# A change to a kernel

A Trainium2 kernel in raw Bass. Each change is traced through the code before it is run; then its result is given, and at the end why.

## The inputs

The reference program's inputs, by name, type and shape:

~~~text
x: float32 [3125, 128]
src: int32 [103125]
dst: int32 [103125]
edge_attr_32: float32 [103125, 32]
edge_attr_64: float32 [103125, 64]
edge_weight: float32 [103125]
L0_gnn_weight: float32 [128, 128]
L0_gnn_bias: float32 [128]
L1_gnn_rad_w0: float32 [64, 256]
L1_gnn_rad_b0: float32 [256]
L1_gnn_rad_w1: float32 [256, 128]
L1_gnn_rad_b1: float32 [128]
L1_gnn_sph_w0: float32 [32, 256]
L1_gnn_sph_b0: float32 [256]
L1_gnn_sph_w1: float32 [256, 128]
L1_gnn_sph_b1: float32 [128]
L1_gnn_wq: float32 [128, 128]
L1_gnn_wk: float32 [128, 128]
L1_gnn_wv: float32 [128, 128]
~~~

## The kernel

This version passes the check below. Parts that the changes do not touch are left out, as marked.

~~~python
from contextlib import ExitStack
import concourse.bass as bass
from concourse import mybir
P = 128
WIN = 42
PARTS = 3
DIGITS = 64
TILES = 4
GE = P * TILES
HEADS, HD = 8, 16
RAD, SPH, HID = 64, 32, 256
EPS = 1e-5
# ... lines 13 to 17 left out
CHUNK = 4
LO = P
NARROW = 8
WIDE = 144
SPAN = 4
# ... lines 23 to 31 left out
class Step:
    def __init__(self, c, unroll=1, i=0, p=0, total=0):
        self.c, self.unroll, self.i, self.p, self.total = c, unroll, i, p, total
    @property
    def n(self):
        return self.i * self.unroll + self.c
    @property
    def tick(self):
        return self.p * self.total + self.n
    def before(self, k):
        return isinstance(self.n, int) and self.n < k
    def is_last(self, k=1):
        return isinstance(self.n, int) and self.n >= self.total - k
    def sub(self, r, j, total):
        return Step(self.c * r + j, self.unroll * r, self.i, self.p, total)
    def span(self, total):
        return Step((self.c + 1) // SPAN, max(1, self.unroll // SPAN), self.i, self.p, total)
    def slot(self, k):
        return self.c % k
    def round(self, k):
        per_pass = (self.total - self.slot(k) + k - 1) // k
        return self.p * per_pass + self.turn(k)
    def turn(self, k):
        return self.i * (self.unroll // k) + self.c // k
    def __add__(self, d):
        return Step(self.c + d, self.unroll, self.i, self.p, self.total)
    def __sub__(self, d):
        return self + (-d)
class MlpSemaphores:
    def __init__(self, sem, sems, w, ring):
# ... lines 62 to 67 left out
        self.s_w = sem(f"s_w_{w}")
        self.s_seed = sem(f"s_seed_{w}")
def run_steps(eng, total, step, p=0, unroll=UNROLL, last=LAST):
    turns = (total - FIRST - last) // unroll
    assert FIRST + turns * unroll + last == total and turns > 0
    for c in range(FIRST):
        step(Step(c, p=p, total=total))
    with eng.Fori(0, turns) as i:
        for j in range(unroll):
            step(Step(FIRST + j, unroll, i, p, total))
    for c in range(total - last, total):
        step(Step(c, p=p, total=total))
def at(eng, value):
# ... lines 81 to 83 left out
def build(nc, x, x_pad, src_idx, src_e, dst_e, dst_row, dst_first, cut_e, rad_t, sph_t, w_l0, b_l0, rad_w0, rad_b0,
          rad_w1, rad_b1, sph_w0, sph_b0, sph_w1, sph_b1, wq, wk, wv, out):
    N, D = x.shape
    NB = x_pad.shape[1]
    NP = NB * P
    G = dst_row.shape[0]
    COLS = G * TILES
    WINDOWS1, WINDOWS2 = NP // NARROW, -(-NP // WIN)
    QROWS = PARTS * WIN
    PAIRS = G // 2
    UNITS = (PAIRS + 1) // 2
    SPANS = (UNITS + 1) // SPAN
    COLS1 = UNITS * 2 * TILES
    DENSE = COLS - COLS1
    KEYS = NB * NARROW
    LEN, LEN1 = SPAN * 2 * TILES, FIRST * 2 * TILES
# ... lines 100 to 106 left out
    HI = NP // DIGITS
    with ExitStack() as ctx:
        def sb(name, shape, dt=F32):
            return ctx.enter_context(nc.sbuf_tensor(name, shape, dt))
        def sem(name):
            return ctx.enter_context(nc.semaphore(name))
# ... lines 113 to 117 left out
        w_d = nc.dram_tensor("w_d", (PAIRS * P, TILES * D), F32).ap()
        q_d = nc.dram_tensor("q_d", (NP + WIN, PARTS, D), BF16).ap()
        acc = sb("acc", [P, NP + WIDE])
        nodes = sb("nodes", [P, NB, D])
        arena = sb("arena", [P, RING2 * TILES * 2 * D])
        count = sb("count", [P, 2 * NB * WIDE])
        late = sb("late", [P, 3 * 2 * GE + GE])
        idx = sb("idx", [P, 4, 2 * TILES], I32)
        onehot = sb("onehot", [P, 2, 2 * TILES, WIN])
# ... lines 127 to 136 left out
        relrow0 = sb("relrow0", [PAIRS, 2, GE])
        relrow = sb("relrow", [PAIRS, 2, GE], BF16)
        base_f = sb("base_f", [P, PAIRS])
        base_i = sb("base_i", [1, PAIRS], I32)
# ... lines 141 to 146 left out
        span_f = sb("span_f", [1, SPANS])
        span_i = sb("span_i", [1, SPANS], I32)
# ... lines 149 to 155 left out
        iota_win = sb("iota_win", [P, WIN])
        iota_part = sb("iota_part", [P, 1])
        iota_row = sb("iota_row", [1, WIN, PARTS])
# ... lines 159 to 182 left out
        def part(tile, at, n):
            return tile[:, at:at + n], at + n
        def part_bf(tile, at, n):
            return tile[:, at:at + n // 2].bitcast(BF16), at + n // 2
        def part_i(tile, at, n):
            return tile[:, at:at + n].bitcast(I32), at + n
        prod, to = part(late, 0, 2 * TILES * D)
        prod = prod.rearrange("p (k f) -> p k f", k=2)
        msg, to = part(late, to, 2 * TILES * D)
        msg = msg.rearrange("p (k t f) -> p k t f", k=2, t=TILES)
# ... lines 193 to 201 left out
        dst_rowi = dst_rowi[0:PAIRS, :].rearrange("p (k e) -> p k e", k=2)
        base_bi, to = part_i(late, to, PAIRS)
        gath1, to = part(arena, 0, 4 * TILES * D)
        gath1 = gath1.rearrange("p (k f) -> p k f", k=4)
        xs_sb, to = part(arena, to, NB * D)
        xs_sb = xs_sb.rearrange("p (b f) -> p b f", b=NB)
        check, to = part(arena, to, COLS + 2 * DENSE)
        src_i, to = part_i(arena, to, COLS)
        dig_i, _ = part_i(arena, 0, 2 * COLS)
        dig_i = dig_i.rearrange("p (k e) -> p k e", k=2)
        hi_hot, to = part_bf(arena, 0, 4 * HI * DEG_COLS)
        hi_hot = hi_hot.rearrange("p (k t a) -> p k t a", k=4, t=DEG_COLS)
        lo_hot, to = part_bf(arena, 4 * TILES * D, 4 * DIGITS * DEG_COLS)
        lo_hot = lo_hot.rearrange("p (k t a) -> p k t a", k=4, t=DEG_COLS)
        dig, to = part_bf(acc, 0, 4 * DEG_STEPS * DEG_COLS)
        dig = dig.rearrange("p (j c k) -> p j c k", j=2, k=2)
        gath2 = arena[:, :].rearrange("p (k f) -> p k f", k=RING2)
        counts = count[:, :].rearrange("p (k h w) -> p k h w", k=2, h=NB)
        x_t, to = part(count, 0, 2 * CHUNK * P)
        x_t = x_t.rearrange("p (k f) -> p k f", k=2)
        q_rest, to = part(count, to, CHUNK * D)
        q_parts, to = part_bf(count, to, 4 * 3 * CHUNK * D)
        q_parts = q_parts.rearrange("p (k t f) -> p k t f", k=4, t=3)
        x_raw = hid[:, :, :, :].rearrange("p a b c -> p (a b c)")[:, 0:NB * D].rearrange("p (b f) -> p b f", b=NB)
        kv_out = arena[:, 0:4 * CHUNK * 2 * D].rearrange("p (c b f) -> p c b f", c=4, b=CHUNK)
        def blocks(c):
            return range(CHUNK * c, min(NB, CHUNK * (c + 1)))
        bank = [ctx.enter_context(nc.psum_tensor(f"bank{i}", [P, 512], F32)) for i in range(8)]
# ... lines 230 to 239 stand in the diff
        s_const = sem("s_const")
        s_part = sem("s_part")
        s_whi = sem("s_whi")
        s_pre = sem("s_pre")
        s_set = sem("s_set")
        s_viol = sem("s_viol")
        s_hot = sem("s_hot")
        s_degmm = sem("s_degmm")
        s_degp = sem("s_degp")
        s_xsa = sem("s_xsa")
        s_xs = sem("s_xs")
        s_b1 = sem("s_b1")
        s_bias = sem("s_bias")
        s_biasc = sem("s_biasc")
        s_pass1 = sem("s_pass1")
        s_fill = sem("s_fill")
        s_batch = sem("s_batch")
        s_count = sem("s_count")
        s_add = sem("s_add")
        s_span = sem("s_span")
        s_wide = sem("s_wide")
        s_zero = sem("s_zero")
        s_tile = sem("s_tile")
        s_idx1 = sems("s_idx1_", 4)
        s_gath1 = sems("s_gath1_", 4)
        s_hot1 = sem("s_hot1")
        s_sum1 = sem("s_sum1")
        s_acc1 = sem("s_acc1")
# ... lines 268 to 297 left out
        mlp1, mlp2 = MlpSemaphores(sem, sems, 1, 2), MlpSemaphores(sem, sems, 2, 3)
# ... lines 299 to 307 left out
        s_msg = sem("s_msg")
        s_sum2 = sem("s_sum2")
        s_acc2 = sem("s_acc2")
# ... lines 311 to 330 left out
        def groups2(s):
            return [s.sub(4, j, G) for j in range(4) if not s.is_last() or j < 2]
        def pairs2(s):
            return [s.sub(2, j, PAIRS) for j in range(2) if not s.is_last() or j < 1]
        def mlps2(s):
            return [s.sub(3, j, MLPS2) for j in range(3) if not s.is_last() or j < 1]
        @block.sync
        def _(sp):
# ... lines 339 to 350 left out
            def load_features(m, mlp, group):
                edge, k = at(sp, group.n * GE), m.slot(mlp.ring)
                if not m.before(mlp.ring):
                    sp.wait_ge(mlp.s_lo, (m - mlp.ring).tick + 1)
                sp.dma_start(xraw[:, k, 0, :], rad_t[:, ds(edge, GE)]).then_inc(mlp.s_x[k], 16)
                for j in range(2):
                    sp.dma_start(xraw[j * SPH:(j + 1) * SPH, k, 1, :], sph_t[:, ds(edge, GE)]).then_inc(mlp.s_x[k], 16)
            def load_idx(pair, s_idx, s_gath, ring):
                first = at(sp, pair.n * 2)
                if not pair.before(4):
                    for j in range(2):
                        old = (pair - 4).sub(2, j, 2 * pair.total)
                        sp.wait_ge(s_gath[old.slot(ring)], (old.turn(ring) + 1) * 16 * TILES)
                sp.dma_start(idx[:, pair.slot(4), :].rearrange("p (j t) -> p j t", j=2),
                             src_idx[:, ds(first, 2), :]).then_inc(s_idx[pair.slot(4)], 16)
            def store_weights(s):
                row = at(sp, s.n * P)
# ... lines 368 to 370 left out
            def sweep1(s):
                load_idx(s, s_idx1, s_gath1, 4)
                load_features(s, mlp1, s.sub(4, 0, G))
                if not s.before(3):
                    store_weights(s - 3)
                if s.is_last():
# ... lines 377 to 379 left out
            with sp.Fori(0, n_pass1) as p:
                steps1(sp, sweep1, p)
                sp.wait_ge(s_acc1, p * UNITS + UNITS)
# ... lines 383 to 388 left out
            for c in range(CHUNKS):
                n, rows = len(blocks(c)), slice(blocks(c)[0] * P, (blocks(c)[-1] + 1) * P)
                sp.wait_ge(s_projc, blocks(c)[-1] // 2 + 1)
                sp.dma_start(kv_d[rows, :].rearrange("(b p) f -> p b f", p=P),
                             kv_out[:, c % 4, 0:n, :]).then_inc(s_kvt[c % 4], 16)
                sp.wait_ge(s_lo, c + 1)
                for part in range(PARTS):
                    sp.dma_start(q_d[rows, part, :].rearrange("(b p) f -> p b f", p=P),
                                 q_parts[:, c % 4, part, 0:n * D].rearrange("p (b f) -> p b f", f=D)
                                 ).then_inc(s_qt[c % 4], 16)
                    if c == 1:
                        sp.dma_start(q_d[NP:NP + WIN, part, :],
                                     q_parts[0:WIN, 1, part, 0:D]).then_inc(s_qt[1], 16)
            def load_rows(pair):
                a, h = pair.slot(2), slice(2 * pair.slot(2), 2 * pair.slot(2) + 2)
                first = at(sp, pair.n * 2)
                if not pair.before(2):
                    sp.wait_ge(s_hott, (pair - 2).tick * 2 + 2)
                sp.dma_start(relrow_sb[:, h, :],
                             relrow_d[ds(first, 2), :].partition_broadcast(P)).then_inc(s_rr[a], 16)
                base = sp.value_load(base_i[0:1, ds(pair.n, 1)], min_val=0, max_val=NP - 1)
                if not pair.before(2):
                    sp.wait_ge(s_q, (pair - 2).tick * 2 + 2)
                first = at(sp, base * PARTS)
                sp.dma_start(qwin[0:QROWS, a, :],
                             q_d.rearrange("n t f -> (n t) f")[ds(first, QROWS), :]).then_inc(s_qw[a], 16)
            def load_weights(s):
                row = at(sp, s.n * P)
                if not s.before(2):
                    sp.wait_ge(s_qkw, (s - 2).sub(4, 0, G).tick + 1)
                sp.dma_start(w_sb[:, s.slot(2), :], w_d[ds(row, P), :]).then_inc(s_wload[s.slot(2)], 16)
            def sweep2(s):
                mlps, first = mlps2(s), s.sub(4, 0, G)
                if s.before(1):
                    for pair in pairs2(s):
                        load_idx(pair, s_idx2, s_gath2, RING2)
                    for j, m in enumerate(mlps):
                        load_features(m, mlp2, first + j + 1)
# ... lines 427 to 435 left out
                for j, pair in enumerate(pairs2(s)):
                    load_idx(pair, s_idx2, s_gath2, RING2)
                    load_rows(pair)
                    if j == 0:
                        load_features(mlps[0], mlp2, first + 1)
                        load_weights(s)
                        if not s.is_last():
                            load_features(mlps[1], mlp2, first + 2)
                    else:
                        load_features(mlps[2], mlp2, first + 3)
            with sp.Fori(0, n_pass2) as p:
                steps2(sp, sweep2, p)
                sp.wait_ge(s_acc2, p * PAIRS + PAIRS)
# ... lines 449 to 461 left out
        def _(pool):
            pool.iota(check[:, 0:KEYS], [[1, KEYS]], base=0, channel_multiplier=0,
# ... lines 464 to 467 left out
            pool.iota(iota_win[:, :], [[1, WIN]], base=0, channel_multiplier=0,
                      allow_small_or_imprecise_dtypes=True).then_inc(s_const, 1)
            pool.iota(iota_row[:, :, :], [[PARTS, WIN], [0, PARTS]], base=0, channel_multiplier=0,
# ... lines 471 to 476 left out
            pool.affine_select(out=ident[:, :], in_=ident[:, :], compare_op=ALU.not_equal, fill=1.0, base=0,
# ... lines 478 to 491 left out
            step(pool.tensor_tensor(rel[:, :].rearrange("p (g t) -> p g t", t=2 * TILES),
                                    dst_f[:, :].rearrange("p (g t) -> p g t", t=2 * TILES),
                                    base_f[:, :].unsqueeze(2).to_broadcast([P, PAIRS, 2 * TILES]), ALU.subtract))
# ... lines 495 to 511 left out
            assert 2 + whole == SPANS
            step_wait(v)
            step(pool.tensor_copy(check[:, 0:COLS], rel[:, :]))
            step(pool.tensor_scalar(check[:, COLS:COLS + DENSE], near[:, :], (WIN - 0.4) / NARROW, None, ALU.mult))
            v = step(pool.tensor_scalar(check[:, COLS + DENSE:COLS + 2 * DENSE], coff[:, :],
                                        (WIN - 0.4) / (WIDE - NARROW + 1), None, ALU.mult))
# ... lines 518 to 555 left out
            def sweep1(s):
                pool.wait_ge(s_idx1[s.slot(4)], s.round(4) * 16 + 16)
                for j in range(2):
                    if not s.before(2):
                        pool.wait_ge(s_sum1, (s - 2).tick + 1)
                    gather(s, j, s_idx1, s_gath1, gath1, xs_d, D)
            def sweep2(s):
                for pair in pairs2(s):
                    pool.wait_ge(s_idx2[pair.slot(4)], pair.round(4) * 16 + 16)
                    for j in range(2):
                        group = pair.sub(2, j, G)
                        if not group.before(RING2):
                            pool.wait_ge(s_msg, (group - RING2).tick + 1)
# ... lines 569 to 574 left out
            with pool.Fori(0, n_pass1) as p:
                steps1(pool, sweep1, p)
                pool.wait_ge(s_acc1, p * UNITS + UNITS)
                start_over(s_gath1, 2 * UNITS, s_again[0])
# ... lines 579 to 582 left out
            with pool.Fori(0, n_pass2) as p:
                steps2(pool, sweep2, p)
                pool.wait_ge(s_acc2, p * PAIRS + PAIRS)
                start_over(s_gath2, G, s_again[1])
        @block.scalar
        def _(act):
# ... lines 589 to 625 left out
            act.activation(b1_full[:, :], bank[4][:, 0:D], ACT.Copy).then_inc(s_biasc, 1)
            act.wait_ge(s_biasc, 1)
            def seed_bias(w_ps, mlp):
                act.activation(w_ps.rearrange("p (t f) -> p t f", t=TILES),
                               b1_full[:, :].unsqueeze(1).to_broadcast([P, TILES, D]), ACT.Copy).then_inc(mlp.s_seed, 1)
            def split_hi(s, mlp):
                k = s.slot(mlp.ring)
                act.wait_ge(mlp.s_x[k], (s.round(mlp.ring) + 1) * 48)
                if not s.before(2):
                    act.wait_ge(mlp.s_l1, ((s - 2).tick + 1) * 4)
                act.activation(xsplit[0:RAD, s.slot(2), :, :], xraw[:, k, :, :], ACT.Copy).then_inc(mlp.s_hi, 1)
            def silu(s, mlp):
                hid_ps = hid1_ps if mlp is mlp1 else hid2_ps
                for c in range(4):
                    act.wait_ge(mlp.s_l1, s.tick * 4 + c + 1)
                    if c == 0 and not s.before(2):
                        act.wait_ge(mlp.s_w, (s - 2).tick + 1)
                    act.activation(hid[:, s.slot(2), c, :], hid_ps[s.sub(4, c, 4 * s.total).slot(len(hid_ps))][:, :], ACT.Silu,
                                   bias=b0[:, c:c + 1]).then_inc(mlp.s_silu, 1)
            def activate(s, mlp):
                if s.before(1):
                    split_hi(s, mlp)
                    split_hi(s + 1, mlp)
                    silu(s, mlp)
                if not s.is_last(2):
                    split_hi(s + 2, mlp)
                if not s.is_last():
                    silu(s + 1, mlp)
            def sweep1(s):
                activate(s, mlp1)
                act.wait_ge(mlp1.s_w, s.tick + 1)
                if not s.before(2):
                    act.wait_ge(s_wstore[s.slot(2)], ((s - 2).round(2) + 1) * 16)
                act.activation(w_sb[:, s.slot(2), :], w1_ps[0][:, :], ACT.Copy).then_inc(s_wcopy, 1)
                if not s.is_last():
                    act.wait_ge(s_wcopy, s.tick + 1)
                    seed_bias(w1_ps[0][:, :], mlp1)
                if s.c % SPAN == SPAN - 1:
                    clear_counts(s.span(SPANS) - 1)
                if s.is_last():
                    clear_counts(s.span(SPANS))
# ... lines 667 to 670 left out
            with act.Fori(0, n_pass1) as p:
# ... lines 672 to 674 left out
                act.wait_ge(s_acc1, p * UNITS + UNITS)
# ... lines 676 to 684 left out
            def copy_transposes(c):
# ... lines 686 to 689 left out
                act.activation(x_t[:, c % 2, cols], bank[2 + c % 2][:, cols], ACT.Copy).then_inc(s_trc, 1)
            def q_hi(c):
# ... lines 692 to 695 left out
                act.activation(q_parts[:, c % 4, 0, cols], bank[4 + c % 2][:, cols], ACT.Copy).then_inc(s_hi, 1)
# ... lines 697 to 700 left out
            def copy_kv(c):
                if c >= 4:
                    act.wait_ge(s_kvt[c % 4], c // 4 * 16)
                for b in blocks(c)[::2]:
                    n = min(2, NB - b)
                    act.wait_ge(s_proj, b + n)
                    act.activation(kv_out[:, c % 4, b % CHUNK:b % CHUNK + n, :].rearrange("p b f -> p (b f)"),
                                   bank[6 + b // 2 % 2][:, 0:n * 2 * D], ACT.Copy).then_inc(s_projc, 1)
# ... lines 709 to 723 left out
            def sweep2(s):
                first = s.sub(4, 0, G)
                for j, m in enumerate(mlps2(s)):
                    activate(m, mlp2)
                    if not m.before(1) and not m.is_last():
                        group = first + (j or -1)
                        act.wait_ge(s_qkw, group.tick + 1)
                        seed_bias(w2_ps[(m - 1).slot(2)][:, :], mlp2)
            with act.Fori(0, n_pass2) as p:
                steps2(act, sweep2, p)
                act.wait_ge(s_acc2, p * PAIRS + PAIRS)
# ... lines 735 to 741 left out
        def _(pe):
            def count_src(s):
                b = s.slot(4)
                pe.wait_ge(s_hot, s.n + 1)
                for t in range(DEG_COLS):
                    half = t % 2 * DIGITS
                    mm = pe.matmul(bank[1][half:half + DIGITS, 0:HI], lo_hot[:, b, t, :], hi_hot[:, b, t, :],
                                   start=(isinstance(s.n, int) and s.n == 0 and t < 2),
                                   stop=(isinstance(s.n, int) and s.n == DEG_STEPS - 1 and t >= DEG_COLS - 2),
                                   skip_group_check=True)
                mm.then_inc(s_degmm, 1)
# ... lines 753 to 755 left out
            pe.matmul(bank[0][:, 0:1], ones[:, :], small[:, 2:3], start=True, stop=True).then_inc(s_viol, 1)
            for c in range(DEG_LOOP, DEG_STEPS):
                count_src(Step(c, total=DEG_STEPS))
            pe.wait_ge(s_pre, PRE.passes)
            n_pass1, n_pass2 = passes(pe, 1), passes(pe, 2)
            pe.wait_ge(s_wts, WEIGHTS)
            pe.wait_ge(s_set, SET.all)
            pe.wait_ge(s_whi, 2)
            pe.wait_ge(s_b1, 16)
            pe.matmul(bank[4][:, :], ones_bf[:, :], b1_bf[:, :], start=True, stop=True).then_inc(s_bias, 1)
            pe.wait_ge(s_biasc, 1)
            def layer1(s, mlp, chunks=range(4)):
                b, hid_ps = s.slot(2), hid1_ps if mlp is mlp1 else hid2_ps
                k = len(hid_ps)
                if 0 in chunks:
                    pe.wait_ge(mlp.s_lo, s.tick + 1)
                for c in chunks:
                    if not s.before(1) or c >= k:
                        pe.wait_ge(mlp.s_silu, s.tick * 4 + c + 1 - k)
                    to = hid_ps[s.sub(4, c, 4 * s.total).slot(k)][:, :]
                    m, cols = c // 2, slice((c % 2) * P, (c % 2) * P + P)
                    mm = pe.matmul(to, w0_hi[:, m, cols], xsplit[:, b, m, :], start=True, stop=(m == 1))
# ... lines 778 to 784 stand in the diff
                    if s.before(seeded):
                        pe.matmul(w_ps[:, :], ones_bf[:, :], b1_bf[:, :], start=True, stop=False, skip_group_check=True)
                    else:
                        earlier = Step(s.c - seeded, s.unroll, s.i, s.p, s.total - seeded)
                        pe.wait_ge(mlp.s_seed, earlier.tick + 1)
                for c in chunks:
                    pe.wait_ge(mlp.s_silu, s.tick * 4 + c + 1)
# ... lines 792 to 820 stand in the diff
                if not batch.before(2):
                    pe.wait_ge(s_add, (batch - 2).tick * 2 + 2)
                for t in range(2):
                    mm = pe.matmul(count_ps[j % 2][:, t * KEYS:(t + 1) * KEYS], low_hot[:, 2 * j + t, :],
                                   key_hot[:, 2 * j + t, :], start=True, stop=True, skip_group_check=True)
                mm.then_inc(s_count, 1)
            def sum_span(k, tiles):
                pe.wait_ge(s_add, tiles)
                for h in range(NB):
                    mm = pe.matmul(span_ps, xs_sb[:, h, :], counts[:, k.slot(2), h, :], start=(h == 0),
                                   stop=(h == NB - 1), skip_group_check=True)
                mm.then_inc(s_span, 1)
            def sweep1(s):
                dense = not s.is_last()
                if s.before(1):
                    layer1(s, mlp1)
                else:
                    pe.wait_ge(s_wcopy, s.tick)
                if not dense:
                    pe.wait_ge(s_acc1, s.tick)
                    sum_span(s.span(SPANS), (s.p + 1) * DENSE)
                if dense:
                    count_batch(s, 0)
                    layer1(s + 1, mlp1)
                    count_batch(s, 1)
# ... lines 846 to 856 stand in the diff
                pe.wait_ge(s_acc1, p * UNITS + UNITS)
                pe.wait_ge(s_again[0], p + 1)
                pe.wait_ge(s_wide, p * SPANS + SPANS)
                pe.wait_ge(s_wcopy, p * UNITS + UNITS)
            def convolve(c):
                if c >= 2:
                    pe.wait_ge(s_row, blocks(c - 2)[-1] + 1)
                for b in blocks(c):
                    at = b % CHUNK * D
                    mm = pe.matmul(bank[c % 2][:, at:at + D], acc[:, b * P:(b + 1) * P], w_l0_sb[:, :],
                                   start=True, stop=True, skip_group_check=True)
                mm.then_inc(s_conv, 1)
            def transpose(c):
                if c >= 2:
                    pe.wait_ge(s_trc, c - 1)
                for b in blocks(c):
                    pe.wait_ge(s_norm, b + 1)
                    at = b % CHUNK * P
                    mm = pe.transpose(bank[2 + c % 2][:, at:at + P], nodes[:, b, :], ident[:, :])
                mm.then_inc(s_tr, 1)
            def project(c):
                pe.wait_ge(s_trc, c + 1)
                if c >= 2:
                    pe.wait_ge(s_rest, c - 1)
                for b in blocks(c):
                    at = b % CHUNK * P
                    mm = pe.matmul(bank[4 + c % 2][:, at:at + D], x_t[:, c % 2, at:at + P], wqkv[:, 0:D],
                                   start=True, stop=True, skip_group_check=True)
                mm.then_inc(s_projq, 1)
                for b in blocks(c):
                    if b >= 4 and b % 2 == 0:
                        pe.wait_ge(s_projc, b // 2 - 1)
                    at, to = b % CHUNK * P, b % 2 * 2 * D
                    pe.matmul(bank[6 + b // 2 % 2][:, to:to + 2 * D], x_t[:, c % 2, at:at + P], wqkv[:, D:3 * D],
                              start=True, stop=True, skip_group_check=True).then_inc(s_proj, 1)
            convolve(0)
            convolve(1)
            for c in range(CHUNKS):
                if c + 2 < CHUNKS:
                    convolve(c + 2)
                transpose(c)
                if c >= 1:
                    project(c - 1)
            project(CHUNKS - 1)
            pe.wait_ge(s_projc, (NB + 1) // 2)
            def expand_q(g):
                pair, j = Step(g.c // 2, max(1, g.unroll // 2), g.i, g.p, PAIRS), g.slot(2)
                pe.wait_ge(s_hott, g.tick + 1)
                if j == 0:
                    pe.wait_ge(s_qw[pair.slot(2)], (pair.round(2) + 1) * 16)
                if not g.before(2):
                    pe.wait_ge(s_qk, (g - 2).tick + 1)
                for t in range(TILES):
                    to, edges = q_ps[j][:, t * D:(t + 1) * D], slice(t * P, (t + 1) * P)
# ... lines 911 to 957 stand in the diff
            for c in range(CHUNKS):
                if c >= 2:
                    pe.wait_ge(s_frow, c - 1)
                for b in blocks(c):
                    at = b % CHUNK * P
                    mm = pe.transpose(bank[c % 2][:, at:at + P], acc[:, b * P:(b + 1) * P], ident[:, :])
                mm.then_inc(s_ftr, 1)
        @block.vector
        def _(dve):
            done = [0]
            def pre(ins):
                done[0] += 1
                ins.then_inc(s_pre, 1)
                return done[0]
            def pre_wait(v):
                dve.wait_ge(s_pre, v)
            def pair_bcast(row):
                return row.unsqueeze(2).to_broadcast([P, PAIRS, 2 * TILES])
            def by_pair(t):
                return t.rearrange("p (g t) -> p g t", t=2 * TILES)
            dve.wait_ge(s_const, 3)
            dve.wait_ge(s_src, 16)
# ... lines 980 to 987 left out
            def hots(s):
                b = s.slot(4)
                if not s.before(4):
# ... lines 991 to 1003 left out
            v = pre(dve.tensor_scalar(small[:, 0:1], small[:, 0:1], WIN - 0.5, None, ALU.is_gt))
# ... lines 1005 to 1008 left out
            for c in range(DEG_LOOP, DEG_LOOP + 4):
                hots(Step(c, total=DEG_STEPS))
            dve.wait_ge(s_viol, 1)
            v = pre(dve.tensor_scalar(small[:, 3:4], bank[0][:, 0:1], 0.5, None, ALU.is_lt))
# ... lines 1013 to 1018 left out
            for c in range(DEG_LOOP + 4, DEG_STEPS):
                hots(Step(c, total=DEG_STEPS))
            dve.wait_ge(s_degmm, DEG_STEPS)
            for own, half in ((deg, 0), (deg_odd, DIGITS)):
                by_half = bank[1][half:half + DIGITS, 0:HI].rearrange("p (b h) -> p h b", h=2)
# ... lines 1024 to 1046 left out
            v_rb = pre(dve.tensor_scalar(small[0:PAIRS, 4:5], relrow0[:, 0, 0:1], small[0:PAIRS, 3:4], None, ALU.mult))
            pre(dve.tensor_scalar(span_f[:, :], span_f[:, :], small[0:1, 3:4], None, ALU.mult))
            pre(dve.tensor_scalar(coff_i[:, :], coff[0:1, :], small[0:1, 3:4], None, ALU.mult))
            pre(dve.tensor_scalar(small[:, 5:6], small[:, 3:4], float(WIN - NARROW), float(NARROW), ALU.mult, ALU.add))
# ... lines 1051 to 1054 left out
            pre(dve.tensor_scalar(relrow0[:, :, :], relrow0[:, :, :], small[0:PAIRS, 4:5], None, ALU.subtract))
# ... lines 1056 to 1079 left out
            def start_pass2(p):
                dve.tensor_scalar(relrow[:, :, :], relrow0[:, :, :], off[0:PAIRS, 0:1], float(PARTS),
# ... lines 1082 to 1085 left out
                dve.tensor_scalar(off[:, :], off[:, :], float(WIN), None, ALU.add).then_inc(s_pass2, 1)
                dve.wait_ge(s_pass2, p * 4 + 4)
            def one_hot(s):
                at = rel[:, ds(s.n * 2 * TILES, 2 * TILES)].unsqueeze(2).to_broadcast([P, 2 * TILES, WIN])
                nodes_in = iota_win[:, :].unsqueeze(1).to_broadcast([P, 2 * TILES, WIN])
                return dve.tensor_tensor(onehot[:, s.slot(2), :, :], at, nodes_in, ALU.is_equal)
            def split_lo(s, mlp):
                dve.wait_ge(mlp.s_hi, s.tick + 1)
                dve.tensor_tensor(xsplit[RAD:P, s.slot(2), :, :], xraw[:, s.slot(mlp.ring), :, :],
                                  xsplit[0:RAD, s.slot(2), :, :].bitcast(F32), ALU.subtract).then_inc(mlp.s_lo, 1)
            def load(row, first, n, most):
                _, values = nc.values_load_multi_w_load_instructions(
                    row[0:1, ds(first, n)], engines=[mybir.EngineType.DVE], min_val=0, max_val=most,
                    skip_runtime_bounds_check_because="the rows hold node numbers and offsets checked against the width")
                return values
            def add_window(base, width, ps, s_sum, value, s_acc, tick):
                dve.wait_ge(s_sum, value)
                here = acc[:, ds(base, width)]
                dve.tensor_tensor(here, here, ps, ALU.add).then_inc(s_acc, 1)
# ... lines 1105 to 1110 left out
            def add_counts(s, j, t, offset):
                tile, span = s.sub(2 * TILES, 2 * j + t, DENSE), s.span(SPANS)
                if t == 0:
                    dve.wait_ge(s_count, s.sub(BATCHES, j, BATCHES * (UNITS - 1)).tick + 1)
                if not tile.before(1):
                    dve.wait_ge(s_add, tile.tick)
                if j == 0 and t == 0 and s.c % SPAN == SPAN - 1 and not span.before(2):
                    dve.wait_ge(s_zero, (span - 2).tick + 1)
                here = counts[:, span.slot(2), :, ds(offset, NARROW)]
                dve.tensor_tensor(here, here, count_ps[j % 2][:, t * KEYS:(t + 1) * KEYS].rearrange("p (h w) -> p h w", h=NB),
                                  ALU.add).then_inc(s_add, 1)
            def sweep1(s):
                dense, more = not s.is_last(), not s.is_last(2)
                closing = s.c % SPAN == SPAN - 1
                if s.before(1):
                    one_hot(s).then_inc(s_hot1, 1)
                    split_lo(s, mlp1)
                    split_lo(s + 1, mlp1)
                    for j in range(BATCHES):
                        hots(s, j)
                bases = load(base_i, s.n, 1, NP - 1)
                offsets = load(coff_i, s.n * 2 * TILES, 2 * TILES, WIDE - NARROW) if dense else None
                def batch(j):
                    for t in range(2 if dense else 0):
# ... lines 1135 to 1139 left out
                if more:
                    split_lo(s + 2, mlp1)
                if closing:
                    add_span(s.span(SPANS) - 1, load(span_i, (s.span(SPANS) - 1).n, 1, NP - 1)[0])
                batch(2)
                if dense:
                    if not s.before(1):
                        dve.wait_ge(s_sum1, s.tick)
                    one_hot(s + 1).then_inc(s_hot1, 1)
                if s.is_last():
                    base = load(span_i, s.span(SPANS).n, 1, NP - 1)[0]
                    dve.wait_ge(s_acc1, s.tick)
                    add_span(s.span(SPANS), base)
                    dve.wait_ge(s_wide, s.span(SPANS).tick + 1)
                if closing:
                    dve.wait_ge(s_wide, s.span(SPANS).tick)
                if not s.before(1):
                    dve.wait_ge(s_acc1, s.tick)
                add_window(bases[0], WIN, sum1_ps, s_sum1, s.tick + 1, s_acc1, s.tick)
                batch(3)
            def add_span(k, base):
                add_window(base, WIDE, span_ps, s_span, k.tick + 1, s_wide, k.tick)
            dve.wait_ge(s_fill, 2)
            with dve.Fori(0, n_pass1) as p:
                start_pass1(p)
                steps1(dve, sweep1, p)
                dve.wait_ge(s_wide, p * SPANS + SPANS)
                dve.wait_ge(s_zero, p * SPANS + SPANS)
# ... lines 1168 to 1186 left out
            def layer0_row(b):
                if b % CHUNK == 0:
                    dve.wait_ge(s_conv, b // CHUNK + 1)
                at = b % CHUNK * D
                dve.scalar_tensor_tensor(out=nodes[:, b, :], in0=bank[b // CHUNK % 2][:, at:at + D],
# ... lines 1192 to 1199 left out
            def split_q(c):
# ... lines 1201 to 1204 left out
                dve.tensor_tensor(q_rest[:, cols], bank[4 + c % 2][:, cols], q_parts[:, c % 4, 0, cols],
# ... lines 1206 to 1222 left out
            def pair_of(g):
                return Step(g.c // 2, max(1, g.unroll // 2), g.i, g.p, PAIRS)
            def kv(g):
                return gath2[:, g.slot(RING2), :].rearrange("p (t c f) -> p t c f", t=TILES, c=2)
            def one_hot_t(g):
# ... lines 1228 to 1230 left out
                if not g.before(2):
# ... lines 1232 to 1234 left out
            def times_k(g):
                j = g.slot(2)
                dve.wait_ge(s_gath2[g.slot(RING2)], (g.turn(RING2) + 1) * 16 * TILES)
                dve.wait_ge(s_q, g.tick + 1)
                if not g.before(2):
# ... lines 1240 to 1242 left out
            def times_w(g, s=None, m=None):
# ... lines 1244 to 1248 left out
                else:
                    dve.wait_ge(mlp2.s_w, m.tick + 1)
                    w = w2_ps[m.slot(2)][:, :]
                dve.tensor_tensor(prod[:, j, :], prod[:, j, :], w, ALU.mult).then_inc(s_qkw, 1)
            def head_sums(g):
                j = g.slot(2)
                dve.wait_ge(s_qkw, g.tick + 1)
                dve.tensor_reduce(red[:, j, :, :].rearrange("p t h -> p (t h)"),
                                  prod[:, j, :].rearrange("p (h d) -> p h d", d=HD), AX.X, ALU.add).then_inc(s_red, 1)
            def times_cutoff(g):
                j = g.slot(2)
                weight = cut[:, ds(g.n * TILES, TILES)].unsqueeze(2).to_broadcast([P, TILES, HEADS])
                dve.wait_ge(s_red, g.tick + 1)
                dve.tensor_tensor(alpha[:, j, :, :], red[:, j, :, :], weight, ALU.mult).then_inc(s_al, 1)
            def message(g):
                j = g.slot(2)
                a = alpha[:, j, :, :].unsqueeze(3).to_broadcast([P, TILES, HEADS, HD])
                dve.wait_ge(s_al, g.tick + 1)
                if not g.before(2):
                    dve.wait_ge(s_sum2, (g - 2).tick + 1)
                dve.tensor_tensor(msg[:, j, :, :].rearrange("p t (h d) -> p t h d", d=HD),
                                  kv(g)[:, :, 1, :].rearrange("p t (h d) -> p t h d", d=HD), a,
                                  ALU.mult).then_inc(s_msg, 1)
            def add_pair(pair, base):
                if not pair.before(1):
                    dve.wait_ge(s_acc2, pair.tick)
                add_window(base, WIN, sum2_ps, s_sum2, pair.tick * 2 + 2, s_acc2, pair.tick)
            def sweep2(s):
                g, m, pairs = s.sub(4, 0, G), mlps2(s), pairs2(s)
                last = s.is_last()
                if s.before(1):
                    split_lo(m[0], mlp2)
                    one_hot(pairs[0])
                    one_hot_t(g)
                    one_hot_t(g + 1)
                    times_k(g)
                    split_lo(m[1], mlp2)
                    one_hot_t(g + 2)
                    bases = load(base_i, 0, 1, NP - 1)
                else:
                    bases = load(base_i, s.n * 2 - 1, 2, NP - 1)
                    times_w(g - 1, m=m[0] - 1)
                times_w(g, s=s)
                if not s.before(1):
                    head_sums(g - 1)
                if not last:
                    split_lo(m[2], mlp2)
                if not s.before(1):
                    times_cutoff(g - 1)
                times_k(g + 1)
                if not s.before(1):
                    message(g - 1)
                head_sums(g)
                if not last:
                    one_hot_t(g + 3)
                times_cutoff(g)
                message(g)
                times_w(g + 1, m=m[0])
# ... lines 1307 to 1318 stand in the diff
                split_lo(m[2] + 1, mlp2)
                one_hot_t(g + 4)
# ... lines 1321 to 1330 stand in the diff
                one_hot(pairs[1] + 1)
                times_k(g + 4)
            pre_wait(v_off)
            dve.wait_ge(s_clear, 1)
            dve.wait_ge(s_part, 16)
            with dve.Fori(0, n_pass2) as p:
                start_pass2(p)
                steps2(dve, sweep2, p)
                dve.wait_ge(s_acc2, p * PAIRS + PAIRS)
                dve.wait_ge(s_again[1], p + 1)
            def layer1_row(b):
                if b % CHUNK == 0:
                    c = b // CHUNK
                    rows = nodes[:, b:blocks(c)[-1] + 1, :].rearrange("p b f -> p (b f)")
                    dve.wait_ge(s_ftr, c + 1)
                    dve.tensor_tensor(rows, rows, bank[c % 2][:, 0:len(blocks(c)) * D], ALU.add).then_inc(s_frow, 1)
            for c in range(CHUNKS):
                statistics(c, layer1_row, s_frow, lambda b: b // CHUNK + 1, s_fbn, s_fmv)
                variance(c, s_fmv, s_fvar)
                if c >= 1:
                    scale_and_shift(c - 1, s_fstd, s_finv, s_fshift)
            scale_and_shift(CHUNKS - 1, s_fstd, s_finv, s_fshift)
# ... lines 1353 to 1407 left out
~~~

## The check

Each version is built for the chip and then run in the instruction-level simulator with its race detector on. The run must end, and the outputs must be finite and agree with the reference within bounds. A version can fail by a data race, a semaphore race, a deadlock, NaN or inf, wrong values, a read of memory that it has not written, or a refusal by the build. The simulator fills memory that was never written with NaN and refuses most reads of bytes that still belong to an earlier tile.

## Change 1, to the kernel above

~~~diff
--- before.py
+++ after.py
@@ -230,10 +230,10 @@
         hid1_ps, hid2_ps = bank[0:4], bank[0:3]
         w1_ps, w2_ps = bank[4:5], bank[3:5]
         count_ps = bank[5:7]
-        sum1_ps = bank[7][:, 2 * WIN:3 * WIN]
-        span_ps = bank[7][:, 5 * WIN:5 * WIN + WIDE]
+        sum1_ps = bank[7][:, 0:WIN]
+        span_ps = bank[7][:, WIN:WIN + WIDE]
         q_ps = bank[5:7]
-        sum2_ps = bank[7][:, 2 * WIN:3 * WIN]
+        sum2_ps = bank[7][:, 0:WIN]
         s_dst = sem("s_dst")
         s_src = sem("s_src")
         s_wts = sem("s_wts")
@@ -778,7 +778,7 @@
                     if m == 0:
                         mm = pe.matmul(to, w0_lo[:, m, cols], xsplit[:, b, m, :], start=False, stop=True)
                     mm.then_inc(mlp.s_l1, 1)
-            def layer2(s, mlp, w_ps, chunks=range(4)):
+            def layer2(s, mlp, w_ps, chunks=range(4), sums=None):
                 b = s.slot(2)
                 seeded = 1 if mlp is mlp1 else 2
                 if 0 in chunks:
@@ -792,29 +792,26 @@
                     for t in range(TILES):
                         mm = pe.matmul(w_ps[:, t * D:(t + 1) * D], hid[:, b, c, t * P:(t + 1) * P], w1[:, c, :],
                                        start=False, stop=(c == 3), skip_group_check=True)
-                if 3 in chunks:
-                    mm.then_inc(mlp.s_w, 1)
-            def add_tile(rows, b, k):
-                first = k if k + 2 < 2 * TILES else k - 2
-                at = 2 * WIN - (k - first) * WIN
-                return pe.matmul(bank[7][:, at:at + 3 * WIN], rows,
-                                 onehot[:, b, first:first + 3, :].rearrange("p t n -> p (t n)"), start=(k == 0),
-                                 stop=(k == 2 * TILES - 1), skip_group_check=True)
-            def sum1(s):
-                b = s.slot(2)
-                pe.wait_ge(s_hot1, s.tick + 1)
-                if not s.before(1):
-                    pe.wait_ge(s_acc1, s.tick)
-                if s.c % SPAN == SPAN - 1:
-                    pe.wait_ge(s_wide, (s.span(SPANS) - 1).tick + 1)
-                if s.is_last():
-                    pe.wait_ge(s_wide, s.span(SPANS).tick + 1)
-                for j in range(2):
-                    k = 2 * b + j
-                    pe.wait_ge(s_gath1[k], (s.turn(2) + 1) * 16 * TILES)
-                    for t in range(TILES):
-                        mm = add_tile(gath1[:, k, t * D:(t + 1) * D], b, j * TILES + t)
-                mm.then_inc(s_sum1, 1)
+                        if c == 3 and t == TILES - 1:
+                            mm.then_inc(mlp.s_w, 1)
+                        if sums and t % 2 == 1:
+                            sums(2 * c + t // 2)
+            def sum1_tile(s, k):
+                b, j, t = s.slot(2), k // TILES, k % TILES
+                if k == 0:
+                    pe.wait_ge(s_hot1, s.tick + 1)
+                    if not s.before(1):
+                        pe.wait_ge(s_acc1, s.tick)
+                    if s.c % SPAN == SPAN - 1:
+                        pe.wait_ge(s_wide, (s.span(SPANS) - 1).tick + 1)
+                    if s.is_last():
+                        pe.wait_ge(s_wide, s.span(SPANS).tick + 1)
+                if t == 0:
+                    pe.wait_ge(s_gath1[2 * b + j], (s.turn(2) + 1) * 16 * TILES)
+                mm = pe.matmul(sum1_ps, gath1[:, 2 * b + j, t * D:(t + 1) * D], onehot[:, b, k, :], start=(k == 0),
+                               stop=(k == 2 * TILES - 1), skip_group_check=True)
+                if k == 2 * TILES - 1:
+                    mm.then_inc(s_sum1, 1)
             def count_batch(s, j):
                 batch = s.sub(BATCHES, j, BATCHES * (UNITS - 1))
                 pe.wait_ge(s_batch, batch.tick + 1)
@@ -846,11 +843,9 @@
                 if s.c % SPAN == SPAN - 1:
                     pe.wait_ge(s_acc1, s.tick)
                     sum_span(s.span(SPANS) - 1, s.sub(2 * TILES, 0, DENSE).tick)
-                layer2(s, mlp1, w1_ps[0])
+                layer2(s, mlp1, w1_ps[0], sums=lambda k: sum1_tile(s, k))
                 if dense:
                     count_batch(s, 2)
-                sum1(s)
-                if dense:
                     count_batch(s, 3)
             with pe.Fori(0, n_pass1) as p:
                 steps1(pe, sweep1, p)
@@ -911,47 +906,55 @@
                     mm = pe.matmul(to, onehot_t[0:QROWS, j, edges], qwin[0:QROWS, pair.slot(2), :], start=True, stop=True,
                                    skip_group_check=True)
                 mm.then_inc(s_q, 1)
+            def sum2_tile(g, t):
+                pair, j = Step(g.c // 2, max(1, g.unroll // 2), g.i, g.p, PAIRS), g.slot(2)
+                if t == 0:
+                    pe.wait_ge(s_msg, g.tick + 1)
+                    if j == 0 and not pair.before(1):
+                        pe.wait_ge(s_acc2, pair.tick)
+                mm = pe.matmul(sum2_ps, msg[:, j, t, :], onehot[:, pair.slot(2), j * TILES + t, :],
+                               start=(j == 0 and t == 0), stop=(j == 1 and t == TILES - 1), skip_group_check=True)
+                if t == TILES - 1:
+                    mm.then_inc(s_sum2, 1)
             def sum2(g):
-                pair, j = Step(g.c // 2, max(1, g.unroll // 2), g.i, g.p, PAIRS), g.slot(2)
-                pe.wait_ge(s_msg, g.tick + 1)
-                if j == 0 and not pair.before(1):
-                    pe.wait_ge(s_acc2, pair.tick)
                 for t in range(TILES):
-                    mm = add_tile(msg[:, j, t, :], pair.slot(2), j * TILES + t)
-                mm.then_inc(s_sum2, 1)
-            def mlp_group(m, group):
+                    sum2_tile(g, t)
+            def mlp_group(m, group, sums):
                 if not m.is_last():
                     layer1(m + 1, mlp2, range(3))
                 w_ps = w2_ps[m.slot(2)]
                 if not m.before(2):
                     pe.wait_ge(s_qkw, (group - (2 if m.slot(3) == 2 else 3)).tick + 1)
-                layer2(m, mlp2, w_ps, range(1))
+                layer2(m, mlp2, w_ps, range(1), sums)
                 if not m.is_last():
                     layer1(m + 1, mlp2, range(3, 4))
-                layer2(m, mlp2, w_ps, range(1, 4))
+                layer2(m, mlp2, w_ps, range(1, 4), sums)
             def sweep2(s):
                 mlps, first = mlps2(s), s.sub(4, 0, G)
                 if s.before(1):
                     layer1(mlps[0], mlp2)
                     expand_q(first)
                     expand_q(first + 1)
-                mlp_group(mlps[0], first + 1)
+                def two_before(k):
+                    if not s.before(1) and k % 2 == 1:
+                        sum2_tile(first - 2, k // 2)
+                def one_before(k):
+                    if not s.before(1) and k % 2 == 1:
+                        sum2_tile(first - 1, k // 2)
+                def both(k):
+                    sum2_tile(first + k // TILES, k % TILES)
+                mlp_group(mlps[0], first + 1, two_before)
                 if s.is_last():
                     sum2(first - 1)
                     sum2(first)
                     sum2(first + 1)
                     return
                 expand_q(first + 2)
-                if not s.before(1):
-                    sum2(first - 1)
-                mlp_group(mlps[1], first + 2)
+                mlp_group(mlps[1], first + 2, one_before)
                 expand_q(first + 3)
-                sum2(first)
-                sum2(first + 1)
-                mlp_group(mlps[2], first + 3)
+                mlp_group(mlps[2], first + 3, both)
                 expand_q(first + 4)
                 expand_q(first + 5)
-                sum2(first + 2)
             with pe.Fori(0, n_pass2) as p:
                 steps2(pe, sweep2, p)
                 pe.wait_ge(s_acc2, p * PAIRS + PAIRS)
@@ -1307,12 +1310,12 @@
                 if not last:
                     times_k(g + 2)
                 head_sums(g + 1)
+                times_cutoff(g + 1)
+                message(g + 1)
                 if not s.before(1):
                     add_pair(pairs[0] - 1, bases[0])
-                times_cutoff(g + 1)
                 if not last:
                     one_hot(pairs[1])
-                message(g + 1)
                 if last:
                     add_pair(pairs[0], bases[1])
                     return
@@ -1321,10 +1324,10 @@
                 times_w(g + 2, m=m[1])
                 times_k(g + 3)
                 head_sums(g + 2)
-                add_pair(pairs[0], bases[-1])
                 times_cutoff(g + 2)
                 one_hot_t(g + 5)
                 message(g + 2)
+                add_pair(pairs[0], bases[-1])
                 if not s.is_last(2):
                     split_lo(m[2] + 2, mlp2)
                     one_hot_t(g + 6)
~~~

### Trace

1. The hunks in order.
   - Bank 7 views: `sum1_ps` and `sum2_ps` move to columns 0:42, and `span_ps` to 42:186.
   - `layer2` gains `sums`. It increments `s_w` at c=3, t=3 and calls `sums(2*c+t//2)` on odd t.
   - `add_tile` and `sum1` become `sum1_tile`, 42 columns wide. It touches `gath1`, `onehot`, `s_hot1`, `s_acc1`, `s_wide`, `s_gath1` and `s_sum1`.
   - PE `sweep1`: the sums run inside `layer2`, and count batches 2 and 3 follow.
   - `sum2_tile`, `mlp_group` and PE `sweep2`: the sums of groups 4s-2, 4s-1, 4s and 4s+1 move inside the three MLP groups.
   - DVE `sweep2`: `times_cutoff(g+1)` and `message(g+1)` move before `add_pair(pairs[0] - 1)`, and `add_pair(pairs[0])` moves after `message(g+2)`.

2. Layout of bank 7. 42+144 = 186 columns, under 512. The old `add_tile` wrote 126 columns so that window k fell on 84:126. The new output is [128,42], from a 128-column `gath1` slice and a 42-column `onehot` slice, which have the same partitions. All three views name the same new columns for writer and reader. The operands remain SBUF into PSUM and the fp32 output is 4-byte aligned. No stale offset remains in the printed lines.

3. Tile count. In `layer2`, c=0 gives k=0,1; c=1 gives 2,3; c=2 gives 4,5; c=3 gives 6,7. All eight tiles occur once. `start` is at k=0 and `stop` plus `s_sum1` at k=7. `s_w` sits on the c=3, t=3 matmul, issued just before `sums(7)`. With chunks split as range(1) and range(1,4), c=3 still occurs once per MLP.

4. Do interleaved accumulation groups clear each other's bits? The Trainium skill's PSUM page says a first matmul clears bits over the whole 2 KiB bank in the written quadrants. Weights use bank 4 in pass 1 and banks 3 and 4 in pass 2. The hidden layer uses 0:4 or 0:3; counts and q use 5 and 6. Only sum and span share bank 7. `sum_span` issues all NB matmuls before `layer2`, so it is complete as a group before k=0 starts. In pass 2 the group of pair 2s-1 stays open over `expand_q(first + 2)`, which writes bank 5. No clear reaches it.

5. Can PE write bank 7 while DVE reads it? For an ordinary s, k=0 waits `s_acc1 >= s.tick`, so the sum of s-1 has been read. At s.c=3, `sum_span` waits `s_acc1 >= s.tick` first, then k=0 waits `s_wide >= 1` for span 0. On the last unit both `pe.wait_ge(s_acc1, s.tick)` and `s_wide >= s.span(SPANS).tick + 1` stand. At pass end PE waits the full `s_acc1` and `s_wide`. Every crossing is ordered by a wait.

6. Does moving sum1 ahead of batch 2 make a cycle at a closing unit? PE at k=0 needs `s_hot1 >= s.tick+1`, issued in DVE sweep s-1, and `s_wide` from `add_span` in sweep s. DVE reaches `add_span` after the earlier batches and `split_lo(s + 2)`, ahead of `batch(2)`. `split_lo(s + 2)` needs `split_hi(s + 2)`, which ACT runs in `activate(s)` before `act.wait_ge(mlp1.s_w, s.tick + 1)`. Its features are loaded in SP sweep s+2 before `store_weights(s - 1)`; the preceding SP sweep stored only s-2. So nothing needs `s_w` of s. DVE `batch(2)` then waits for count batch 2, which PE issues after `layer2`, without any need of that DVE batch. `count_batch(s, 3)` needs the adds of batch 1, already past. Lines 1135 to 1139 are left out, so the inside of the batch helper is not judged beyond the printed waits.

7. Gathers and one-hots in pass 1. For s=0, `sum1_tile` waits `s_gath1[0]` at k=0 and `s_gath1[1]` at k=4; for s=1 slots 2 and 3; for s=2 again 0 and 1 with turn 1. The pool overwrites only after `s_sum1 >= (s-2).tick+1`. `one_hot(s + 1)` waits `s_sum1 >= s.tick`, which protects the slot used by s-1. Closed.

8. Pass 2 indices. At s=0 `two_before` and `one_before` do nothing, and `both` sums groups 0 and 1. At s=1, `two_before` at k=1,3,5,7 sums t=0..3 of group 2 (pair 1, j=0), `one_before` group 3, and `both` groups 4 and 5. The last sweep sums 4s-2, then explicitly 4s-1, 4s and 4s+1. Each group occurs once, in order; the increments of `s_sum2` remain sequential. In the loop, `Step(g.c // 2, ...)` for c=4c'-2 gives 2c'-1, the right pair and slot 1.

9. Cycle through `both`? It needs `s_msg >= first+1`, `s_acc2 >= 2s`, and at k=4 `s_msg >= first+2`. DVE's `message(g)` needs sum g-2, made in MLP group 0. `message(g + 1)` needs sum g-1, made in MLP group 1. Before it, `times_w(g + 1, m=m[0])` needs the first MLP and `times_k(g + 2)` needs `expand_q(first + 2)`, issued before the second. Then `add_pair(pairs[0] - 1)` waits `s_sum2 >= 4s`, also available. All are met before MLP group 2 finishes.

10. Does MLP group 2 wait on a DVE instruction beyond one that waits on it? `layer1(m + 1)` needs `split_lo(m[2] + 1)`, placed before `times_w(g + 2, m=m[1])`. The weight bank needs `s_qkw >= first+2`, from `times_w(g+1)`. The seed for m[2] is written by ACT at j=1 after that same count. `message(g + 2)` waits for sum g, the first half of `both`; moved `add_pair(pairs[0])` waits for the second half. PE needs neither to finish. `times_k(g + 3)` needs `expand_q(first + 3)`, issued before the group. No cycle.

11. Next sweep's first group. `two_before` waits `s_msg >= 4s-1` and `s_acc2 >= 2s-1`. Both come from the preceding DVE sweep, whose `add_pair` needs only `s_sum2 >= 4s-2`, the end of `both`. `layer1` needs `split_lo(m[2] + 2)`, after that add and hence reachable. For the last sweep `sum2(first)` needs `add_pair(pairs[0] - 1)`, now after `message(g + 1)`, which itself needs only `sum2(first - 1)`. Lines 427 to 435 of SP are left out; the printed SP waits in `sweep2` and its load helpers name `s_hott`, `s_q`, `s_qkw`, `s_lo` and gathers, none of them `s_sum2`.

12. Buffers under the DVE reorder. `one_hot(pairs[1])` overwrites slot 1 of pair 2s-1, yet it follows `add_pair(pairs[0] - 1)`, which waited for both its sums. `one_hot(pairs[1] + 1)` follows `add_pair(pairs[0])`, protecting slot 0. PE reads pair 2s+1 only after `message(g + 2)`, later on strict-FIFO DVE than its one-hot. `msg` is reused only after `s_sum2 >= (g-2).tick+1`. `times_cutoff` waits `s_red` and `message` waits `s_al`, so the tighter adjacency has real waits. `acc` additions remain serial through `s_acc2`.

13. No fault follows from the printed lines. The riskiest new access is `two_before` writing bank 7 after the delayed `add_pair`; `pe.wait_ge(s_acc2, pair.tick)` closes the race and step 11 shows it reachable. The forecast is a pass, with a small remainder for a longer wait chain through the omitted lines.

Verdict before the run: it passes the check (chance of passing: 88 in 100).

### Result

The version passed the check. It also gave the right result on a Trainium2 chip.

## Why change 1 passed

A near version failed with a data race:

~~~text
PsumBankConflict: PSUM bank conflict (core 0): DVE READ(bank7) and the earlier PE WRITE(bank7) both use PSUM bank 7, partitions 0-31, and nothing orders them: the earlier instruction is PE instruction #3331 and engine DVE is only synchronized with PE instructions through #3322.
Prior Instruction I-8951 :  PE Matmult out=[dt.float32@bank7_set:[[512, 128], [1, 42]]] in=[dt.float32@onehot_set+84:[[672, 128], [1, 42]], dt.float32@late_set+1280:[[3584, 128], [1, 128]]] start_tensor_calc=False stop_tensor_calc=False tile_size=(128, 128) tile_position=(0, 0) 
[cut]
~~~

From that version to this one (the hunks that bear on the fault; 2 others are left out):

~~~diff
--- before.py
+++ after.py
@@ -234,5 +234,5 @@
         span_ps = bank[7][:, WIN:WIN + WIDE]
         q_ps = bank[5:7]
-        sum2_ps = bank[7][:, 0:2 * WIN].rearrange("p (k n) -> p k n", k=2)
+        sum2_ps = bank[7][:, 0:WIN]
         s_dst = sem("s_dst")
         s_src = sem("s_src")
@@ -911,7 +911,7 @@
                 if t == 0:
                     pe.wait_ge(s_msg, g.tick + 1)
-                    if j == 0 and not pair.before(2):
-                        pe.wait_ge(s_acc2, pair.tick - 1)
-                mm = pe.matmul(sum2_ps[:, pair.slot(2), :], msg[:, j, t, :], onehot[:, pair.slot(2), j * TILES + t, :],
+                    if j == 0 and not pair.before(1):
+                        pe.wait_ge(s_acc2, pair.tick)
+                mm = pe.matmul(sum2_ps, msg[:, j, t, :], onehot[:, pair.slot(2), j * TILES + t, :],
                                start=(j == 0 and t == 0), stop=(j == 1 and t == TILES - 1), skip_group_check=True)
                 if t == TILES - 1:
@@ -1279,5 +1276,5 @@
                 if not pair.before(1):
                     dve.wait_ge(s_acc2, pair.tick)
-                add_window(base, WIN, sum2_ps[:, pair.slot(2), :], s_sum2, pair.tick * 2 + 2, s_acc2, pair.tick)
+                add_window(base, WIN, sum2_ps, s_sum2, pair.tick * 2 + 2, s_acc2, pair.tick)
             def sweep2(s):
                 g, m, pairs = s.sub(4, 0, G), mlps2(s), pairs2(s)
~~~

The easiest place to break is bank 7 in pass 2. PE now starts a pair's sum inside the MLP groups while DVE may still be reading the previous pair's window in `add_pair`. `sum2_tile` keeps this right with `pe.wait_ge(s_acc2, pair.tick)` at j=0, t=0: pair n starts only after n windows have been read and added. The wait can be met. For pair 2s, `both` needs `add_pair(pairs[0] - 1)`, whose two sums PE issued in the first two MLP groups.

The near version used `pair.tick - 1` and gave the two pairs separate columns, 0:42 and 42:84. Its message names a PE write to bank7, [1, 42], from onehot+84 and late+1280. With `msg` starting at 1024, these are tile t=2, j=0, pair slot 0, so an even pair. The message as printed does not name the DVE instruction; it is likely `add_pair` reading the odd pair before it in the other columns. DVE was synchronized with PE only through #3322, while the write was #3331.

The deciding rule is on the Trainium skill's PSUM page: two engines may not use one bank and quadrant at once, even in disjoint columns. The message applies it to bank 7, partitions 0-31. Separate columns therefore cannot replace the wait.

The trace in hindsight. The forecast was right. Step 9 with step 13 decided it: `s_acc2 >= 2s` is required at the start of `both` and is reachable, and step 13 quotes the wait. Step 13 picks `two_before` as the riskiest access; the even slot in the near message points to the start of an even pair, which here is `both`, or `sum2(first)` in the last sweep, guarded by the same line. Step 6 rested on left-out lines for the position of the earlier batches, and step 11 for part of SP's sweep. Step 12 leans on DVE queue order for the one-hot reaching PE. The simulator pass settles the reachability doubts of steps 6, 9, 10 and 11 there; the chip's right result is reported separately.

To carry over. When PSUM sums are moved earlier among other matmuls, check that the first write of each new sum waits for the other engine's read of the previous one in that bank; disjoint columns do not replace that wait. Then check that the wait can be met from the new position.
